# A change to a kernel

A Trainium2 kernel in raw Bass. Each change is traced through the code before it is run; then its result is given, and at the end why.

## The inputs

From the reference program:

~~~python
kernel_name = 'mk_gnn_resnorm_d4_gnn_r32_60a571'
~~~

The reference program's inputs, by name, type and shape:

~~~text
x: float32 [3125, 256]
src: int32 [53125]
dst: int32 [53125]
edge_weight: float32 [53125]
L0_gnn_W: float32 [256, 256]
L0_gnn_b: float32 [256]
L1_gnn_W_rel: float32 [256, 256]
L1_gnn_b_rel: float32 [256]
L1_gnn_W_root: float32 [256, 256]
L2_gnn_W: float32 [4, 256, 64]
L2_gnn_att: float32 [4, 128]
L3_gnn_W: float32 [256, 256]
L3_gnn_b: float32 [256]
~~~

## The kernel

This version passes the check below. Parts that the changes do not touch are left out, as marked.

~~~python
from collections import namedtuple
from contextlib import ExitStack
import numpy as np
import concourse.bass as bass
from concourse import mybir
ALU = mybir.AluOpType
ACT = mybir.ActivationFunctionType
AX_X = mybir.AxisListType.X
F32 = mybir.dt.float32
BF16 = mybir.dt.bfloat16
I32 = mybir.dt.int32
I16 = mybir.dt.int16
P = 128
WIN = 48
# ... lines 15 to 18 left out
BIG = 1e30
# ... lines 20 to 22 left out
PAN = 4
NPAN = P // PAN
HALF = NPAN // 2
QUAD = 4
PAIR = 2
# ... lines 28 to 34 left out
DLO, DHI = 64, 50
DB = COLS // HALF
NOWHERE = 4095
# ... lines 38 to 43 stand in the diff
    E = src.shape[0]
    H, _, F = w_att.shape
    EP = P
# ... lines 47 to 49 left out
    NT = -(-N // P)
    NPAD = NT * P
# ... lines 52 to 61 left out
    PARTS = 3
    ZG = H * FH + H + H * PARTS // 2
    ES, ED = H * FH, H * FH + H
# ... lines 65 to 68 left out
    SPARSE = list(range(1, NT - 1, 3))
    DENSE = [t for t in range(NT - 1) if t not in SPARSE]
    ND = len(DENSE)
    halves = [Block(t, at, cnt, WIDE) for t in SPARSE for at, cnt in ((0, TEN), (TEN, WIDE - TEN))]
    short = [Block(NT - 1, 0, SHORT, SHORT)]
    LAYER = len(halves) + 1
    blocks = short + halves + short + halves + halves + short
    before = [sum(b.cnt for b in blocks[0:q]) for q in range(len(blocks) + 1)]
# ... lines 77 to 80 left out
    def closes(q):
        return blocks[q].at + blocks[q].cnt == blocks[q].wide
    def placed(first, counts):
        after, q = {}, first
        for k, n in counts:
            after[k] = list(range(q, q + n))
            q += n
# ... lines 88 to 94 stand in the diff
    items0 = {}
    for k in range(ND + 1):
        items0[k] = completed(after0, k - 1) + DENSE[k:k + 1]
    order0 = [t for k in range(ND + 1) for t in items0[k]]
    order1 = [t for k in range(ND) for t in DENSE[k:k + 1] + completed(after1, k)]
    order3 = [t for k in range(ND) for t in DENSE[k:k + 1] + completed(after3, k)]
    place0, place1, place3 = ({t: m for m, t in enumerate(o)} for o in (order0, order1, order3))
    assert sorted(order0) == sorted(order1) == sorted(order3) == list(range(NT))
    def summed0(k):
        return [place0[t] for t in items0.get(k, [])]
    def turned1(k):
        return [place1[t] for t in DENSE[k - 1:k] + completed(after1, k - 1)] if k >= 1 else []
# ... lines 107 to 111 left out
    def slot_of(q, c):
        return c if q < LAYER else q % 2 * TEN + c
    slot_uses = [[sum(slot_of(p, d) == slot_of(q, c) for p in range(q) for d in range(blocks[p].cnt))
                  for c in range(blocks[q].cnt)] for q in range(len(blocks))]
    def landings(s, layers):
        return 16 * sum(slot_of(q, c) == s for q in range(layers * LAYER) for c in range(blocks[q].cnt))
    landed_before = [landings(2 * TEN - SLOTS + s, 2) for s in range(SLOTS)]
# ... lines 119 to 125 stand in the diff
            return ctx.enter_context(nc.sbuf_tensor(name, shape, dt))
        def sem(name):
            return ctx.enter_context(nc.semaphore(name))
# ... lines 129 to 138 left out
        ztab = nc.dram_tensor("attention_rows", (NPAD, ZG), F32, kind="Internal").ap()
        iota_w = sb("iota_w", [P, P])
# ... lines 141 to 168 left out
        far = sb("far", [P, 1])
# ... lines 170 to 183 left out
        big1 = sb("big1", [P, H * NPAD])
        big2 = sb("big2", [P, H * NPAD])
# ... lines 186 to 196 left out
        def carver(whole):
            at = [0]
            def carve(parts, *dims, dt=F32):
                n = int(np.prod(dims))
                words = n if dt in (F32, I32) else -(-n // 2)
                v = whole[0:parts, at[0]:at[0] + words]
                at[0] += words
                if dt != F32:
                    v = v.bitcast(dt)[:, 0:n]
                if len(dims) > 1:
                    names = "abcdef"[:len(dims)]
                    v = v.rearrange(f"p ({' '.join(names)}) -> p {' '.join(names)}", **dict(zip(names, dims)))
                return v
            return carve
        carve = carver(big1)
        y0p = carve(P, NT, 3, D, dt=BF16)
        ac = carve(P, NT, P, dt=BF16)
        carve = carver(big1)
# ... lines 215 to 233 left out
        dst_i = carve(EP, FULL + 1, KC, dt=I32)
        pad_i = carve(P, 2, WIDE, dt=I32)
        pad_w = carve(P, WIDE)
# ... lines 237 to 250 stand in the diff
        carve = carver(ring)
        wrel_r = carve(P, 2, D)
        wroot_r = carve(P, 2, D)
# ... lines 254 to 256 left out
        carve = carver(ring)
        stg = carve(P, SLOTS, H, P)
        carve = carver(ring)
        rows0 = carve(P, TEN, 3 * D, dt=BF16)
        iota2 = carve(P, P, PAIR, dt=BF16)
        digs = [carve(P, 5, HALF, dt=BF16) for _ in range(2)]
# ... lines 263 to 271 stand in the diff
        panel1 = carve(NPAN, 1)
        carve = carver(ring)
        carve(P, 2 * NPAD)
        zts = [carve(P, ZG)]
        carve = carver(work)
        oh = [(carve(P, HP, P, PAIR, dt=BF16), carve(P, HP, NT * PAN, PAIR, dt=BF16),
               carve(P, 3, HP, NT * PAN, PAIR, dt=BF16)) for _ in range(2)]
        carve = carver(work)
        ys = carve(P, DEPTH, D)
        within = carve(EP, GROUPS, KC)
        carve = carver(work)
# ... lines 283 to 296 left out
        banks = [ctx.enter_context(nc.psum_tensor(f"bank{i}", [P, 512], F32)) for i in range(8)]
        cnt_banks, w_banks, out_banks = banks[0:2], banks[2:4], banks[4:6]
# ... lines 299 to 308 left out
        dense_bank, sparse_bank = out_banks
        sparse1_banks, sparse3_banks = banks[2:4], banks[0:2]
        granules = banks[7][0:1, 3 * NPAN:3 * NPAN + NT]
# ... lines 312 to 318 stand in the diff
        s_const, s_dve = sem("s_const"), sem("s_dve")
        s_digits, s_dup = sem("s_digits"), sem("s_dup")
        s_gq, s_hist, s_histc, s_hT, s_colsum, s_colsumc, s_first, s_cur, s_nswb = (
            sem(f"s_{n}") for n in ("gq", "hist", "histc", "hT", "colsum", "colsumc", "first", "cur", "nswb"))
        s_srcs = sem("s_srcs")
        s_tab, s_flat, s_etab = sem("s_tab"), sem("s_flat"), sem("s_etab")
        s_gm, s_gmT, s_dg, s_bb, s_sweeps = (sem(f"s_{n}") for n in ("gm", "gmT", "dg", "bb", "sweeps"))
        s_onehots, s_cnt, s_deg, s_sqd, s_dinv = (sem(f"s_{n}") for n in ("onehots", "cnt", "deg", "sqd", "dinv"))
        s_wT, s_wTc, s_wz = sem("s_wT"), sem("s_wTc"), sem("s_wz")
        b_xT, b_xTc, b_h, b_y, b_p1, b_r1, b_p2, b_p3 = (
            sem(f"b_{n}") for n in ("xT", "xTc", "h", "y", "p1", "r1", "p2", "p3"))
        held = sem("held")
        c_gath, c_raw, c_next, c_off, c_T, c_dig, c_k, c_oh, c_quad, c_cnt, c_cev, c_wad, c_zero, c_dense = (
            sem(f"c_{n}") for n in ("gath", "raw", "next", "off", "T", "dig", "k", "oh", "quad", "cnt", "cev", "wad", "zero",
                                    "dense"))
        tiles = {n: sem(f"tile_{n}") for n in ("u", "mv", "std", "xn", "T", "xnT")}
        e0 = dict(tiles, base=0, **{n: sem(f"e0_{n}") for n in ("rr", "y", "res")})
        e1 = dict(tiles, base=NT, **{n: sem(f"e1_{n}") for n in ("dense", "z", "ed", "zc", "split", "res")})
        e2 = dict(tiles, base=2 * NT, **{n: sem(f"e2_{n}") for n in ("stg", "y", "z", "y3")})
        e3 = dict(tiles, base=3 * NT, **{n: sem(f"e3_{n}") for n in ("dense",)})
        a_loaded = [sem(f"a_loaded{s}") for s in range(4)]
        a_stored = [sem(f"a_stored{j}") for j in range(2)]
# ... lines 341 to 347 stand in the diff
            "shifted", "resc_ready", "prob_ready", "accmul")}
        gathered = rows_landed[2 * TEN - SLOTS:]
        idx_ready = sem("L2_idx_ready")
        edw_loaded = [sem(f"L2_edw_loaded{s}") for s in range(SLOTS)]
        slots1 = [aw[0], aw[1], ring_a[0], ring_a[1]]
        slots3 = [aw[0], aw[1], ring_a[1], ring_a[0]]
# ... lines 354 to 364 left out
        def tile_cols(t):
            return bass.ds(t * P, P)
        def blocks_done(n, q):
            return n * before[q + 1] + TEN
        def rounds_done(n, q, r):
            return n * before[q] + r * blocks[q].cnt + TEN
        def two_blocks_back(n, q, r):
# ... lines 372 to 382 stand in the diff
        @block.sync
        def _(sp):
            sp.wait_ge(s_pad, 1)
            def edges(a, d, extra, loaded):
                whole = bass.AP(d.tensor, d.offset, [[COLS, P - 1], [1, COLS + extra]])
# ... lines 388 to 416 left out
            sp.dma_start(etab[:, :], bass.AP(flat.tensor, 0, [[GRAN * FIELDS, ROWS + 1], [1, P * FIELDS]])).then_inc(s_etab, 16)
# ... lines 418 to 421 left out
            for b in range(0, NT, 5):
                sp.wait_ge(b_p3, b + 5)
                sp.dma_start(y0tab[b * P:(b + 5) * P, :].rearrange("(t p) f -> p t f", p=P),
                             y0p[:, b:b + 5].rearrange("p t j f -> p t (j f)")).then_inc(rows_stored[0], 16)
            sp.wait_ge(s_nswb, 1)
            nswb = sp.value_load(nswb_i[0:1, 0:1], min_val=1, max_val=MOST)
            sp.wait_ge(s_starts, 1)
# ... lines 429 to 440 stand in the diff
                        sp.dma_start(to[j][:, 0:b.cnt], part).then_inc(lists_loaded[j], 16)
                    if q < LAYER:
                        load(src_l0, esrc)
                        load(dst_l0, edst)
                    else:
                        load(src_l1, esrc)
                        load(dst_l1, edst)
                        load(w_l1, ew)
            def load_a(slot, k, s):
                sp.dma_start(slot.rearrange("p b d -> p (b d)"), atab[k]).then_inc(a_loaded[s], 16)
            def store_a(k):
                sp.wait_ge(c_wad, nswb * (QUADS * (k + 1)) + QUADS)
                sp.sem_inc(held, 1)
                sp.dma_start(atab[k], aw[k % 2].rearrange("p b d -> p (b d)")).then_inc(a_stored[k % 2], 16)
            def store_rows1(m):
                t = order0[m]
                sp.wait_ge(e0["y"], m + 1)
                sp.dma_start(y1tab[t * P:(t + 1) * P, :], ybuf[:, t, :]).then_inc(rows_stored[1], 16)
# ... lines 459 to 484 left out
            sp.sem_inc(held, 1)
            sp.wait_ge(s_srcs, 48)
            sp.dma_start(idx, src_all).then_inc(idx_ready, 16)
            def store_z(m):
                t = order1[m]
                sp.wait_ge(e1["split"], 5 * (m + 1))
                sp.wait_ge(e1["zc"], m + 1)
                sp.dma_start(ztab[t * P:(t + 1) * P, :], zts[m % 2]).then_inc(z_stored[m % 2], 16)
            for k in range(ND + 3):
                if 1 <= k < ND - 3:
                    sp.wait_ge(e1["dense"], k)
                    load_a(slots1[(k + 3) % 4], k + 3, (k + 3) % 4)
                for m in turned1(k - 2):
                    store_z(m)
                for q in after1.get(k + 1, []):
# ... lines 500 to 508 stand in the diff
                for g in range(GROUPS):
                    s = g % SLOTS
                    base = sp.value_load(base_i[0:1, g:g + 1], min_val=0, max_val=NPAD - WIN)
                    sp.wait_ge(y["ed_ps"], r * GROUPS + (g + 1))
                    for j in range(2):
                        sp.dma_start(edw[j * WIN:(j + 1) * WIN, s, j, :], ztab[bass.ds(base, WIN), ED:ZG]).then_inc(edw_loaded[s], 16)
            sp.wait_ge(y["added"], nsw * GROUPS + SLOTS)
            sp.sem_inc(held, 1)
            for k in range(3):
                load_a(slots3[k], k, k)
            for t in range(NT):
# ... lines 520 to 523 left out
                sp.dma_start(y3tab[t * P:(t + 1) * P, :], ybuf[:, t, :]).then_inc(rows_stored[2], 16)
# ... lines 525 to 532 left out
            for k in range(1, ND + 1):
                if k < ND - 3:
                    sp.wait_ge(e3["dense"], k)
# ... lines 536 to 546 left out
        def _(pool):
            G = nc.gpsimd
            G.iota(ident[:], [[1, P]], base=0, channel_multiplier=-1, allow_small_or_imprecise_dtypes=True)
            G.iota(iota2, [[1, P], [0, PAIR]], base=0, channel_multiplier=0,
# ... lines 551 to 556 stand in the diff
            nswb = pool.value_load(nswb_i[0:1, 0:1], min_val=1, max_val=MOST)
            pool.wait_ge(s_cur, 1)
            pool.wait_ge(s_etab, 16)
            pool.sem_inc(c_T, 1)
            pool.sem_inc(c_next, 1)
            def edge_rows(col, i):
                pool.wait_ge(c_T, i + 1)
                pool.wait_ge(c_next, i + 1)
                pool.sem_inc(held, 1)
                G.tensor_copy(cur1, cur[:, bass.ds(col, 1)]).then_inc(pool_col, 1)
                G.tensor_copy(panel1, panel[:, bass.ds(col, 1)]).then_inc(pool_col, 1)
                pool.wait_ge(pool_col, 3 * i + 2)
                pool.sem_inc(held, 1)
                G.indirect_dma_start(out=raw.rearrange("p e f -> p (e f)"), out_offset=None, in_=etab[:, :],
                                     in_offset=bass.IndirectOffsetOnAxis(ap=cur1[:, 0:1], axis=0)).then_inc(c_gath, 16)
                G.tensor_scalar(cur2, cur1, float(P // GRAN), float(DEAD), ALU.add, ALU.min).then_inc(pool_col, 1)
                pool.wait_ge(pool_col, 3 * i + 3)
                pool.sem_inc(held, 1)
                G.tensor_copy(cur[:, bass.ds(col, 1)], cur2).then_inc(c_next, 1)
                pool.wait_ge(c_gath, i * 16 + 16)
                pool.sem_inc(held, 1)
                G.tensor_scalar(off, raw[:, :, PID].bitcast(I16), panel1[:, 0:1], 256.0, ALU.is_equal,
                                ALU.mult).then_inc(c_off, 1)
# ... lines 580 to 586 stand in the diff
                        pool.wait_ge(chunk_done, two_blocks_back(nswb, q, r))
                    pool.sem_inc(held, 1)
                    for c in range(b.cnt):
                        s = slot_of(q, c)
                        if q < LAYER:
                            pool.wait_ge(chunk_done, slot0_free(nswb, q, c, r))
                            pool.sem_inc(held, 1)
                            G.indirect_dma_start(
                                out=rows0[:, s, :], out_offset=None, in_=y0tab[:, :],
                                in_offset=bass.IndirectOffsetOnAxis(ap=src_l0[j][:, c:c + 1], axis=0)).then_inc(rows_landed[s], 16)
                        else:
                            G.indirect_dma_start(
                                out=rows1[:, s, :], out_offset=None, in_=(y1tab if q < 2 * LAYER else y3tab)[:, :],
                                in_offset=bass.IndirectOffsetOnAxis(ap=src_l1[j][:, c:c + 1], axis=0)).then_inc(rows_landed[s], 16)
# ... lines 601 to 613 stand in the diff
            pool.sem_inc(held, 1)
            G.memset(big1[:, SPARSE_WORDS:], 0.0)
# ... lines 616 to 633 stand in the diff
                    pool.wait_ge(y["slot_free"], r * GROUPS + (g + 1))
                    pool.sem_inc(held, 1)
                    for c in range(KC):
                        G.indirect_dma_start(
# ... lines 638 to 640 left out
            pool.wait_ge(rows_stored[2], 16 * NT)
# ... lines 642 to 645 left out
        def _(act):
            S = nc.scalar
            act.wait_ge(s_digits, 1)
            S.copy(dlo, dlo_i)
            S.copy(dhi, dhi_i).then_inc(s_dup, 1)
# ... lines 651 to 679 left out
            def deviation(e, t):
                act.wait_ge(e["mv"], e["base"] + t + 1)
                S.activation(std[:, t % 2], mv[:, t % 2, 1:2], ACT.Sqrt, bias=epsc[:, :]).then_inc(e["std"], 1)
            def transposed(e, t, freed):
                act.wait_ge(e["T"], e["base"] + t + 1)
                if t >= 2:
                    act.wait_ge(freed, t - 1)
                S.copy(xnT[:, t % 2], xnT_bank.rearrange("p (k n) -> p k n", k=2)).then_inc(e["xnT"], 1)
# ... lines 688 to 692 left out
            for k in range(ND + 3):
# ... lines 694 to 702 left out
                relating, turning = summed0(k - 2), summed0(k - 1)
# ... lines 704 to 713 left out
            def attention_rows(k):
                act.wait_ge(e1["z"], k + 1)
                act.wait_ge(z_ones, 1)
                if k >= 2:
                    act.wait_ge(z_stored[k % 2], 16 * (k // 2))
                    act.wait_ge(e1["split"], 5 * (k - 1))
                zp = rr_bank[:, 0:ED + H]
                S.copy(edf[:, k % 2], zp[:, ED:ED + H]).then_inc(e1["ed"], 1)
# ... lines 722 to 743 stand in the diff
                def copy_hots(k):
                    i = r * GROUPS + k
                    act.wait_ge(y["hotT_ps"], i + 1)
                    act.wait_ge(y["ed_ps"], i + SLOTS)
                    S.copy(hotT[:], hotT_bank[:, :, 0:EP]).then_inc(y["hotT_ready"], 1)
                def penalties(k):
# ... lines 750 to 752 left out
                    S.activation(pen[:, k % 3].rearrange("p w c -> p c w"), hot16[:, k % SLOTS], ACT.Identity, bias=far[0:EP, :],
                                 scale=3 * BIG).then_inc(y["pen_ready"], 1)
                def exponentials(k):
# ... lines 756 to 758 left out
                    S.activation(resc[:, k % 3, :], dm[:, :], ACT.Exp).then_inc(y["resc_ready"], 1)
# ... lines 760 to 788 left out
        def _(dve):
# ... lines 790 to 803 left out
            link(V.memset(dstf[:, FULL:, :], BIG))
            V.memset(epsc[:], EPS)
            V.memset(keep[:, 1:], 1.0)
            V.memset(keep[:, 0:1], 0.0)
            V.memset(far[:], -3 * BIG)
# ... lines 809 to 814 stand in the diff
            V.tensor_copy(ident16[:], ident[:])
            dve.wait_ge(ld_dst, 48)
            d = dst_e[:, 0:COLS]
# ... lines 818 to 907 left out
            cnt = banks[0][0:DLO, 0:2 * NT].rearrange("p (t b) -> p b t", b=2)
# ... lines 909 to 960 left out
            def add_weights(t, i, q, r):
                dve.wait_ge(c_quad, i * QUADS + (q + 1))
                dve.wait_ge(c_wad, i * QUADS + (q + 1))
                part = aw[t % 2][:, :, q * QUAD * PAN:(q + 1) * QUAD * PAN]
# ... lines 965 to 970 left out
            def normalise(e, t, to):
                dve.wait_ge(e["std"], e["base"] + t + 1)
# ... lines 973 to 975 left out
            def sums0(m, k):
                t, u = order0[m], u2[:, m % 2, :]
                if t in dense_of:
                    dve.wait_ge(c_dense, nswb * (k + 1))
                    bank = dense_bank
                else:
                    dve.wait_ge(chunk_done, sparse_done(nswb, 0, t))
                    bank = sparse_bank
                V.scalar_tensor_tensor(out=u, in0=bank[:, 0:D], scalar=dinv[:, t:t + 1], in1=bias[:, 0, :],
                                       op0=ALU.mult, op1=ALU.add).then_inc(e0["u"], 1)
                dve.wait_ge(e0["u"], m + 1)
                link(V.scalar_tensor_tensor(out=u, in0=u, scalar=0.0, in1=x_sb[:, t, :], op0=ALU.max, op1=ALU.add))
                variance(e0, m)
            def residual(m):
# ... lines 990 to 1015 stand in the diff
                free_half(0, h, first=True)
                one_hot_code(h)
# ... lines 1018 to 1023 stand in the diff
                        dve.wait_ge(c_zero, k + 1)
                    else:
                        dve.wait_ge(a_stored[k % 2], 16 * (k // 2))
                    with dve.Fori(0, nswb) as r:
# ... lines 1028 to 1041 left out
                        one_hot_code(1)
                        one_hot_lo(1)
                        for j in range(3):
# ... lines 1045 to 1059 stand in the diff
            V.tensor_reduce(gmin[:], dstf[:], AX_X, ALU.min)
            link(V.scalar_tensor_tensor(out=within, in0=dstf[:], scalar=BIG / 2, in1=dstf[:], op0=ALU.is_lt, op1=ALU.mult))
            link(V.tensor_scalar(gmin[:], gmin[:], float(N), None, ALU.min))
# ... lines 1063 to 1079 left out
            def split(t):
                part = zts[t % 2][:, ED:ZG].bitcast(BF16).rearrange("p (j h) -> p j h", j=PARTS)
                dve.wait_ge(e1["ed"], t + 1)
                for j in range(PARTS):
                    left = edf[:, t % 2] if j == 0 else edr[:, j - 1]
                    V.tensor_copy(part[:, j, :], left).then_inc(e1["split"], 1)
                    if j < PARTS - 1:
                        dve.wait_ge(e1["split"], 5 * t + 2 * j + 1)
                        V.tensor_tensor(edr[:, j], left, part[:, j, :], ALU.subtract).then_inc(e1["split"], 1)
                        dve.wait_ge(e1["split"], 5 * t + 2 * j + 2)
            def with_bias(k):
                V.tensor_tensor(x_sb[:, k, :], x_sb[:, k, :], bias[:, 1, :], ALU.add).then_inc(e1["res"], 1)
            def sums1(m):
                t = order1[m]
                if t in dense_of:
                    dve.wait_ge(e1["dense"], dense_of[t] + 1)
                    bank = out_banks[dense_of[t] % 2]
                else:
                    dve.wait_ge(chunk_done, sparse_done(nswb, 1, t))
                    bank = sparse1_banks[sparse_order[1].index(t) % 2]
                dve.wait_ge(e1["res"], m + 1)
                V.tensor_tensor(u2[:, m % 2, :], bank[:, 0:D], x_sb[:, t, :], ALU.add).then_inc(e1["u"], 1)
                dve.wait_ge(e1["u"], NT + m + 1)
                variance(e1, m)
                normalise(e1, m, x_sb[:, t, :])
                if m + 1 < NT:
                    with_bias(order1[m + 1])
            with_bias(order1[0])
            for k in range(ND + 2):
                for t in completed(after1, k - 1):
# ... lines 1110 to 1119 stand in the diff
                    sweeps()
            dve.wait_ge(s_sweeps, 1)
            nsw = dve.value_load(nsw_i[0:1, 0:1], min_val=1, max_val=SWEEPS)
            def attention(r):
# ... lines 1124 to 1130 left out
                def one_hots(k):
                    dve.wait_ge(y["slot_free"], number(k) + 1)
                    V.tensor_tensor(hot16[:, k % SLOTS], window.unsqueeze(1).to_broadcast([EP, KC, WIN]),
                                    dstf[:, k, :].unsqueeze(2).to_broadcast([EP, KC, WIN]),
                                    ALU.is_equal).then_inc(y["hot_ready"], 1)
# ... lines 1136 to 1205 left out
                for g in range(-2, GROUPS + 2):
                    for part, k in ((masked, 0), (new_max, -1), (partition_max, 0), (max_change, -1), (one_hots, 2),
                                    (shifted, -1), (logits_ed, 1), (keep_max, -1), (logits_sum, 1), (group_max, 0),
                                    (logits_leaky, 1), (rescale, -2), (logits_zero, 1), (logits_done, 1),
                                    (add_sums, -2)):
# ... lines 1211 to 1217 stand in the diff
                            ALU.subtract).then_inc(y["relok"], 1)
            with dve.Fori(0, nsw) as r:
                V.tensor_scalar(base_i[:], base_f[:], float(NPAD - WIN), None, ALU.min).then_inc(y["based"], 1)
                dve.wait_ge(y["based"], r + 1)
                dve.wait_ge(y["relok"], r + 1)
                dve.sem_inc(held, 1)
                attention(r)
                V.tensor_scalar(dstf[:], dstf[:], float(WIN), None, ALU.subtract).then_inc(y["relok"], 1)
                V.tensor_scalar(base_f[:], base_f[:], float(WIN), None, ALU.add).then_inc(y["moved"], 1)
# ... lines 1227 to 1271 left out
        def _(pe):
            mm = nc.tensor.matmul
# ... lines 1274 to 1284 left out
            for c in range(CGRP):
                ins = mm(banks[5][0:NPAN, 0:NT], gq_lo[:, c, :], gq_hi[:, c, :], start=(c == 0), stop=(c == CGRP - 1),
                         skip_group_check=True)
# ... lines 1288 to 1366 left out
            def aggregate(i):
                pe.wait_ge(c_cev, i * QUADS + (QUADS + 2))
                for b in range(NT):
                    for j in range(3):
                        ins = mm(dense_bank[:, 0:D], ac[:, b, :], y0p[:, b, j, :], start=False, stop=False,
                                 skip_group_check=True)
                ins.then_inc(c_dense, 1)
            def turn_x_next(e, m, t):
                pe.wait_ge(e["xn"], e["base"] + m + 1)
                if m >= 1:
                    pe.wait_ge(e["xnT"], e["base"] + m)
                for k in range(2):
                    ins = T(xnT_bank[:, k * P:(k + 1) * P], x_sb[:, t, k * P:(k + 1) * P], ident[:, :])
                ins.then_inc(e["T"], 1)
# ... lines 1381 to 1388 left out
            def first_dense(items):
                for m in items:
                    t = order0[m]
                    pe.wait_ge(e0["y"], m + 1)
                    ins = mm(out_banks[0][:, 0:D], slots1[0][:, t, :], ybuf[:, t, :], start=(m == 0), stop=(m == NT - 1),
                             skip_group_check=True)
# ... lines 1395 to 1398 left out
            def scatter0(q):
                b = blocks[q]
                if opens(q):
# ... lines 1402 to 1404 left out
                    init0(sparse_bank, b.tile)
                with pe.Fori(0, nswb) as r:
                    pe.wait_ge(hot_made, nswb * q + r + 1)
# ... lines 1408 to 1414 stand in the diff
                b, order = blocks[q], sparse_order[v]
                j = order.index(b.tile)
                bank = pair[j % 2]
                if opens(q):
                    if j >= 2:
                        pe.wait_ge(e["u"], e["base"] + place[order[j - 2]] + 1)
# ... lines 1421 to 1427 stand in the diff
                        if e is e3 and s >= 2 * TEN - SLOTS:
                            landed = landed + nsw * landed_between[s - (2 * TEN - SLOTS)]
                        pe.wait_ge(rows_landed[s], landed)
                        mm(bank[:, 0:D], hot1[:, q % 2, c, :], rows1[:, s, :], start=False, stop=False,
                           skip_group_check=True).then_inc(chunk_done, 1)
            pe.wait_ge(b_p3, NT)
            pe.wait_ge(s_wTc, 2)
            pe.sem_inc(c_cev, 2)
            pe.sem_inc(c_wad, QUADS)
            pe.sem_inc(chunk_done, TEN)
            turn_fields(0, -1)
            for k in range(ND + 3):
                if k < ND:
                    if k >= 1:
                        pe.wait_ge(e0["u"], place0[DENSE[k - 1]] + 1)
# ... lines 1443 to 1451 left out
                relating, turning = summed0(k - 2), summed0(k - 1)
# ... lines 1453 to 1471 left out
            first_dense(range(summed0(ND - 2)[0], NT)).then_inc(e1["dense"], 1)
            def dense(k, bank, slots, yready, e, place, buffers, taken=0):
                s = k % 4
                pe.wait_ge(a_loaded[s], 16 * (k // 4 + 1 + (ND // 4 if e is e3 else 0)))
                if k >= buffers:
                    pe.wait_ge(e["u"], e["base"] + place[DENSE[k - buffers]] + 1)
                for b in range(taken, NT):
                    if k == 0:
                        pe.wait_ge(yready, b + 1)
                    ins = mm(bank[:, 0:D], slots[s][:, b, :], ybuf[:, b, :], start=(b == 0), stop=(b == NT - 1),
                             skip_group_check=True)
                ins.then_inc(e["dense"], 1)
            def attention_inputs(t):
                pe.wait_ge(e1["xnT"], NT + t + 1)
                if t >= 1:
                    pe.wait_ge(e1["zc"], t)
                for k in range(2):
# ... lines 1489 to 1496 stand in the diff
                    dense(k, out_banks[k % 2], slots1, e0["y"], e1, place1, 2)
                if k == 1:
                    pe.wait_ge(s_gm, 1)
# ... lines 1500 to 1514 left out
            def attention_products(r):
# ... lines 1516 to 1552 left out
                def stream(bank, times):
                    for _ in range(times):
                        mm(bank[0:32, :].rearrange("p (a b) -> p a b", a=4), ident16[:, 0:32], columns, start=True, stop=True,
                           skip_group_check=True)
# ... lines 1557 to 1648 left out
~~~

## The check

Each version is built for the chip and then run in the instruction-level simulator with its race detector on. The run must end, and the outputs must be finite and agree with the reference within bounds. A version can fail by a data race, a semaphore race, a deadlock, NaN or inf, wrong values, a read of memory that it has not written, or a refusal by the build. The simulator fills memory that was never written with NaN and refuses most reads of bytes that still belong to an earlier tile.

## Change 1, to the kernel above

~~~diff
--- before.py
+++ after.py
@@ -38,6 +38,7 @@
 WIDE = 18
 TEN = 10
 SHORT = 8
+LISTS = 3
 Block = namedtuple("Block", "tile at cnt wide")
 def gnn_program(nc, x, src, dst, edge_weight, w0, b0, w_rel, b_rel, w_root, w_att, att, w3, b3, out):
     N, D = x.shape
@@ -88,7 +89,7 @@
         assert q == first + LAYER
         return after
     after0 = placed(0, [(k, 1 + (k == ND - 1)) for k in range(ND)])
-    after1 = placed(LAYER, [(k, 1 + (k in (7, 12))) for k in range(1, ND)])
+    after1 = placed(LAYER, [(k, 1 + (k in (6, 9, 12))) for k in range(1, ND - 1)])
     after3 = placed(2 * LAYER, [(k, 1 + (k in (5, 8, 11, 13))) for k in range(3, ND)])
     def completed(after, k):
         return [blocks[q].tile for q in after.get(k, []) if closes(q)]
@@ -119,7 +120,7 @@
     landed_between = [16 * KC * len(range(s, GROUPS, SLOTS)) for s in range(SLOTS)]
     def list_loads(q):
         return 16 * (2 if q < LAYER else 3)
-    loads_before = [sum(list_loads(p) for p in range(q % 2, q, 2)) for q in range(len(blocks))]
+    loads_before = [sum(list_loads(p) for p in range(q % LISTS, q, LISTS)) for q in range(len(blocks))]
     ctx = ExitStack()
     with ctx:
         def sb(name, shape, dt=F32):
@@ -237,14 +238,15 @@
         carve = carver(big1)
         rows1 = carve(P, 2 * TEN, D)
         hot1 = carve(P, 2, TEN, P)
-        src_l1 = [carve(P, TEN, dt=I32) for _ in range(2)]
-        dst_l1 = [carve(P, TEN, dt=I32) for _ in range(2)]
-        w_l1 = [carve(P, TEN) for _ in range(2)]
+        src_l1 = [carve(P, TEN, dt=I32) for _ in range(LISTS)]
+        dst_l1 = [carve(P, TEN, dt=I32) for _ in range(LISTS)]
+        w_l1 = [carve(P, TEN) for _ in range(LISTS)]
         rel1 = [carve(P, TEN) for _ in range(2)]
-        SPARSE_WORDS = 2 * TEN * D + 2 * TEN * P + 8 * TEN
+        SPARSE_WORDS = 2 * TEN * D + 2 * TEN * P + (3 * LISTS + 2) * TEN
         ybuf = big2[:, 0:2 * NPAD].rearrange("p (t f) -> p t f", f=D)
         aw = [big2[:, (2 + j) * NPAD:(3 + j) * NPAD].rearrange("p (b d) -> p b d", b=NT) for j in range(2)]
         ring_a = [ring[:, j * NPAD:(j + 1) * NPAD].rearrange("p (b d) -> p b d", b=NT) for j in range(2)]
+        HALF_ROWS = NT // 2 * D
         acc_h = big1[:, :].rearrange("p (k n) -> p k n", k=H)
         runmax = big2[:, :].rearrange("p (k n) -> p k n", k=H)
         rows = ring[:, :].rearrange("p (s c z) -> p s c z", s=SLOTS, c=KC)
@@ -263,9 +265,11 @@
         raw = carve(NPAN, P, FIELDS, dt=BF16)
         off = carve(NPAN, P, dt=BF16)
         keep = carve(P, MOST)
-        hot0 = carve(P, TEN // PAIR, P, PAIR, dt=BF16)
-        src_l0 = [carve(P, TEN, dt=I32) for _ in range(2)]
-        dst_l0 = [carve(P, TEN, dt=I32) for _ in range(2)]
+        hot0 = carve(P, 2 * TEN // PAIR, P, PAIR, dt=BF16)
+        src_l0 = [carve(P, TEN, dt=I32) for _ in range(LISTS)]
+        dst_l0s = carve(P, LISTS * TEN, dt=I32)
+        dst_l0 = [dst_l0s[:, j * TEN:(j + 1) * TEN] for j in range(LISTS)]
+        first_node = carve(P, LAYER)
         rel0 = carve(P, TEN, dt=BF16)
         cur1 = carve(NPAN, 1, dt=I32)
         cur2 = carve(NPAN, 1, dt=I32)
@@ -312,7 +316,7 @@
         s_pad = sem("s_pad")
         s_elist, s_starts = sem("s_elist"), sem("s_starts")
         rows_stored = [sem(f"rows_stored{v}") for v in range(3)]
-        lists_loaded = [sem(f"lists_loaded{j}") for j in range(2)]
+        lists_loaded = [sem(f"lists_loaded{j}") for j in range(LISTS)]
         rows_landed = [sem(f"rows_landed{s}") for s in range(2 * TEN)]
         rel_ready, hot_made, chunk_done, pool_col = sem("rel_ready"), sem("hot_made"), sem("chunk_done"), sem("pool_col")
         ld_dst, ld_src, ld_ew, ld_dsti, ld_x, ld_wts = (sem(f"ld_{n}") for n in ("dst", "src", "ew", "dsti", "x", "wts"))
@@ -341,7 +345,7 @@
         z_stored = [sem(f"z_stored{j}") for j in range(2)]
         out_stored = [sem(f"out_stored{j}") for j in range(2)]
         z_ones = sem("z_ones")
-        acc_clear, cleared, edw_clear = sem("acc_clear"), sem("cleared"), sem("edw_clear")
+        acc_clear, cleared, edw_clear, half_read = sem("acc_clear"), sem("cleared"), sem("edw_clear"), sem("half_read")
         y = {n: sem(f"L2_{n}") for n in (
             "slot_free", "hot_ready", "added", "based", "moved", "relok", "pen_ready", "hotT_ps", "hotT_ready", "ed_ps", "lg",
             "val_ready", "vmax_ready", "vmaxT", "mg_ready", "mb", "mnew_ready", "dm_ready", "rm_ready",
@@ -372,11 +376,14 @@
             if q == 0:
                 return r * blocks[0].cnt + TEN
             return n * before[q - 1] + r * blocks[q].cnt + (r > 0) * (n * blocks[q - 1].cnt) + TEN
+        def three_blocks_back(n, q, r):
+            done = before[max(q - 2, 0)]
+            return n * done + r * blocks[q].cnt + (r > 0) * (n * (before[q] - done)) + TEN
         def slot0_free(n, q, c, r):
             other = min(blocks[q].cnt, blocks[max(q - 1, 0)].cnt)
             return rounds_done(n, q, r) - max(0, other - c - 1)
         def lists_here(n, q, r):
-            return n * loads_before[q] + r * list_loads(q) + list_loads(q)
+            return n * loads_before[q] + r * list_loads(q) + (list_loads(q) + 1)
         def sparse_done(n, v, t):
             return blocks_done(n, last_block[v, t])
         block = ctx.enter_context(nc.Block())
@@ -429,12 +436,12 @@
             sp.wait_ge(s_elist, 96)
             sp.wait_ge(s_wz, 1)
             def lists(q):
-                b, j = blocks[q], q % 2
+                b, j = blocks[q], q % LISTS
                 start = sp.value_load(starts[0:1, b.tile:b.tile + 1], min_val=0, max_val=CAP)
                 with sp.Fori(0, nswb) as r:
                     edge = start + r * (P * b.wide)
                     edge = (edge * (edge < CAP) + CAP * (edge >= CAP)).with_bounds(min_val=0, max_val=CAP)
-                    sp.wait_ge(chunk_done, two_blocks_back(nswb, q, r))
+                    sp.wait_ge(chunk_done, three_blocks_back(nswb, q, r))
                     sp.sem_inc(held, 1)
                     def load(to, table):
                         part = table[bass.ds(edge, P * b.wide)].rearrange("(p j) -> p j", j=b.wide)[:, b.at:b.at + b.cnt]
@@ -500,9 +507,9 @@
                     lists(q)
             sp.wait_ge(s_sweeps, 1)
             nsw = sp.value_load(nsw_i[0:1, 0:1], min_val=1, max_val=SWEEPS)
+            sp.wait_ge(edw_clear, 1)
             sp.wait_ge(z_stored[0], 16 * (NT - NT // 2))
             sp.wait_ge(z_stored[1], 16 * (NT // 2))
-            sp.wait_ge(edw_clear, 1)
             with sp.Fori(0, nsw) as r:
                 sp.wait_ge(y["based"], r + 1)
                 sp.sem_inc(held, 1)
@@ -551,6 +558,9 @@
                    allow_small_or_imprecise_dtypes=True)
             G.iota(iota_w[:], [[1, P]], base=0, channel_multiplier=0, allow_small_or_imprecise_dtypes=True)
             G.iota(panel[:], [[NPAN, NT]], base=0, channel_multiplier=1, allow_small_or_imprecise_dtypes=True)
+            G.iota(first_node[:, 1:].rearrange("p (t h) -> p t h", h=2), [[3 * P, len(SPARSE)], [0, 2]], base=SPARSE[0] * P,
+                   channel_multiplier=0, allow_small_or_imprecise_dtypes=True)
+            G.memset(first_node[:, 0:1], float((NT - 1) * P))
             G.iota(steps[:], [[WIN, SWEEPS]], base=WIN, channel_multiplier=0,
                    allow_small_or_imprecise_dtypes=True).then_inc(s_const, 1)
             pool.wait_ge(s_nswb, 1)
@@ -580,7 +590,7 @@
                 pool.wait_ge(c_off, i + 1)
                 G.tensor_tensor(raw[:, :, CODE], raw[:, :, CODE], off, ALU.add).then_inc(c_raw, 1)
             def gathers(q):
-                b, j = blocks[q], q % 2
+                b, j = blocks[q], q % LISTS
                 with pool.Fori(0, nswb) as r:
                     pool.wait_ge(lists_loaded[j], lists_here(nswb, q, r))
                     if q >= LAYER:
@@ -601,13 +611,14 @@
             for j in range(2):
                 G.memset(aw[j], 0.0).then_inc(c_zero, 1)
             edge_rows(DENSE[0], 0)
-            pool.wait_ge(rows_stored[0], 16 * (NT // 5))
-            pool.wait_ge(s_wz, 1)
             for k in range(ND):
                 this, following = DENSE[k], DENSE[min(k + 1, ND - 1)]
                 with pool.Fori(0, nswb) as r:
                     edge_rows((this + (r >= nswb - 1) * (following - this)).with_bounds(min_val=this, max_val=following)
                               if following > this else this, nswb * k + r + 1)
+                if k == 0:
+                    pool.wait_ge(rows_stored[0], 16 * (NT // 5))
+                    pool.wait_ge(s_wz, 1)
                 for q in after0[k]:
                     gathers(q)
             pool.wait_ge(c_dense, nswb * ND)
@@ -616,18 +627,22 @@
             pool.wait_ge(rows_stored[1], 16 * NT)
             for q in range(LAYER, 2 * LAYER):
                 gathers(q)
-            for j in range(2):
-                pool.wait_ge(e1["dense"], ND - 3 + j)
-                G.memset(aw[j].rearrange("p b d -> p (b d)"), -BIG).then_inc(cleared, 1)
             G.memset(edw.rearrange("p s j w -> p (s j w)"), 0.0).then_inc(edw_clear, 1)
-            pool.wait_ge(chunk_done, blocks_done(nswb, 2 * LAYER - 1))
+            last = 2 * LAYER - 1
+            pool.wait_ge(chunk_done, blocks_done(nswb, last - 1))
             pool.sem_inc(held, 1)
-            G.memset(big1[:, 0:SPARSE_WORDS], 0.0).then_inc(acc_clear, 1)
-            pool.wait_ge(z_stored[0], 16 * (NT - NT // 2))
-            pool.wait_ge(z_stored[1], 16 * (NT // 2))
+            G.memset(rows1[:, (last - 1) % 2 * TEN:((last - 1) % 2 + 1) * TEN, :], 0.0)
+            G.memset(hot1[:, (last - 1) % 2], 0.0)
+            pool.wait_ge(chunk_done, blocks_done(nswb, last))
+            pool.sem_inc(held, 1)
+            G.memset(rows1[:, last % 2 * TEN:(last % 2 + 1) * TEN, :], 0.0)
+            G.memset(hot1[:, last % 2], 0.0)
+            G.memset(big1[:, 2 * TEN * (D + P):SPARSE_WORDS], 0.0).then_inc(acc_clear, 1)
             pool.wait_ge(s_sweeps, 1)
             nsw = pool.value_load(nsw_i[0:1, 0:1], min_val=1, max_val=SWEEPS)
             pool.wait_ge(idx_ready, 16)
+            pool.wait_ge(z_stored[0], 16 * (NT - NT // 2))
+            pool.wait_ge(z_stored[1], 16 * (NT // 2))
             with pool.Fori(0, nsw) as r:
                 for g in range(GROUPS):
                     s = g % SLOTS
@@ -722,22 +737,41 @@
                 S.copy(zts[k % 2][:, ES:ED], zp[:, ES:ED])
                 S.copy(zts[k % 2][:, 0:H * FH].rearrange("p (h f) -> p h f", h=H)[:, :, 0:F],
                        zp[:, 0:H * FH].rearrange("p (h f) -> p h f", h=H)[:, :, 0:F]).then_inc(e1["zc"], 1)
+            def cleared_max(part):
+                words = part.shape[1]
+                S.activation(part, far[:].to_broadcast([P, words]), ACT.Copy, scale=1.0 / 3).then_inc(cleared, 1)
+            def half_max(j):
+                cleared_max(big2[:, j * HALF_ROWS:HALF_ROWS if j == 0 else 2 * NPAD])
             for k in range(ND + 2):
                 rowing, turning = turned1(k - 1), turned1(k)
                 for t in completed(after1, k - 1):
                     deviation(e1, place1[t])
-                for m in rowing[:1]:
+                for m in rowing[:1] if k < ND else []:
                     attention_rows(m)
-                for m in turning[:1]:
-                    transposed(e1, m, e1["z"])
-                for t in DENSE[k:k + 1]:
-                    deviation(e1, place1[t])
-                for m in rowing[1:]:
-                    attention_rows(m)
-                for m in turning[1:]:
-                    transposed(e1, m, e1["z"])
-            act.wait_ge(e1["dense"], ND)
-            S.activation(big2[:, 0:2 * NPAD], far[:].to_broadcast([P, 2 * NPAD]), ACT.Copy, scale=1.0 / 3).then_inc(cleared, 1)
+                if k == ND - 1:
+                    for m in rowing[1:]:
+                        attention_rows(m)
+                    for m in turning:
+                        transposed(e1, m, e1["z"])
+                        attention_rows(m)
+                    act.wait_ge(half_read, 1)
+                    half_max(0)
+                    deviation(e1, place1[DENSE[k]])
+                elif k < ND:
+                    for m in turning[:1]:
+                        transposed(e1, m, e1["z"])
+                    deviation(e1, place1[DENSE[k]])
+                    for m in rowing[1:]:
+                        attention_rows(m)
+                    for m in turning[1:]:
+                        transposed(e1, m, e1["z"])
+                    if k >= ND - 3:
+                        act.wait_ge(e1["dense"], k)
+                        cleared_max(aw[(k - 1) % 2].rearrange("p b d -> p (b d)"))
+                elif k == ND:
+                    transposed(e1, turning[0], e1["z"])
+                    attention_rows(turning[0])
+            half_max(1)
             act.wait_ge(s_sweeps, 1)
             nsw = act.value_load(nsw_i[0:1, 0:1], min_val=1, max_val=SWEEPS)
             with act.Fori(0, nsw) as r:
@@ -809,6 +843,9 @@
             V.memset(ones[:], 1.0)
             V.memset(wz[:], 0.0)
             V.memset(zero16[:], 0.0)
+            for j in range(LISTS):
+                dve.sem_inc(lists_loaded[j], 1)
+            V.memset(dst_l0s, NOWHERE)
             dve.wait_ge(s_const, 1)
             link(V.tensor_scalar(upper[:], ident[0:NPAN, 0:NPAN], 0.0, None, ALU.is_gt))
             link(V.tensor_scalar(ident[:], ident[:], 0.0, None, ALU.is_equal))
@@ -990,26 +1027,43 @@
                 t = order0[m]
                 dve.wait_ge(e0["y"], m + 1)
                 V.tensor_tensor(x_sb[:, t, :], rr_bank[:, 0:D], x_sb[:, t, :], ALU.add).then_inc(e0["res"], 1)
-            def relative(q, r, rel, dst_l):
-                b, j = blocks[q], q % 2
-                dve.wait_ge(lists_loaded[j], lists_here(nswb, q, r))
-                V.tensor_scalar(rel[:, 0:b.cnt], dst_l[j][:, 0:b.cnt], float(b.tile * P), None, ALU.subtract).then_inc(rel_ready, 1)
-                dve.wait_ge(rel_ready, nswb * q + r + 1)
-            def hots0(q):
-                b, pairs = blocks[q], blocks[q].cnt // PAIR
+            def hot_rows(to):
+                V.tensor_tensor(to, iota2.unsqueeze(1).to_broadcast([P, TEN // PAIR, P, PAIR]),
+                                rel0.rearrange("p (q c) -> p q c", q=TEN // PAIR).unsqueeze(2).to_broadcast(
+                                    [P, TEN // PAIR, P, PAIR]), ALU.is_equal).then_inc(hot_made, 1)
+            def first_hots0():
+                dve.wait_ge(lists_loaded[0], list_loads(0) + 1)
+                V.tensor_scalar(rel0, dst_l0[0], first_node[:, 0:1], None, ALU.subtract).then_inc(rel_ready, 1)
+                dve.wait_ge(rel_ready, 1)
+                hot_rows(hot0[:, 0:TEN // PAIR])
+            def next_hots0(q):
+                j, following = q % LISTS, (q + 1) % LISTS
                 with dve.Fori(0, nswb) as r:
-                    relative(q, r, rel0, dst_l0)
-                    dve.wait_ge(chunk_done, rounds_done(nswb, q, r))
-                    V.tensor_tensor(hot0[:, 0:pairs], iota2.unsqueeze(1).to_broadcast([P, pairs, P, PAIR]),
-                                    rel0[:, 0:b.cnt].rearrange("p (q c) -> p q c", q=pairs).unsqueeze(2).to_broadcast(
-                                        [P, pairs, P, PAIR]), ALU.is_equal).then_inc(hot_made, 1)
+                    last = r >= nswb - 1
+                    dve.wait_ge(lists_loaded[j], lists_here(nswb, q, r + 1 - last))
+                    at = j * TEN
+                    if q + 1 < LAYER:
+                        dve.wait_ge(lists_loaded[following], nswb * loads_before[q + 1] + last * list_loads(q + 1) + 1)
+                        at = (at + last * ((following - j) * TEN)).with_bounds(min_val=0, max_val=(LISTS - 1) * TEN)
+                    dve.wait_ge(chunk_done, rounds_done(nswb, q, r) + (1 - last) * blocks[q].cnt - last * (r * blocks[q].cnt))
+                    node = (q + last).with_bounds(min_val=q, max_val=q + 1) if q + 1 < LAYER else q
+                    half = (q % 2 + last * (1 - 2 * (q % 2))).with_bounds(min_val=0, max_val=1)
+                    dve.wait_ge(hot_made, nswb * q + r + 1)
+                    V.tensor_scalar(rel0, dst_l0s[:, bass.ds(at, TEN)], first_node[:, bass.ds(node, 1)], None,
+                                    ALU.subtract).then_inc(rel_ready, 1)
+                    dve.wait_ge(rel_ready, nswb * q + r + 2)
+                    hot_rows(hot0[:, bass.ds(half * (TEN // PAIR), TEN // PAIR)])
             def hots1(q):
                 b, j = blocks[q], q % 2
+                dst_l, w_l = dst_l1[q % LISTS], w_l1[q % LISTS]
                 with dve.Fori(0, nswb) as r:
-                    relative(q, r, rel1[j], dst_l1)
+                    dve.wait_ge(lists_loaded[q % LISTS], lists_here(nswb, q, r))
+                    V.tensor_scalar(rel1[j][:, 0:b.cnt], dst_l[:, 0:b.cnt], float(b.tile * P), None,
+                                    ALU.subtract).then_inc(rel_ready, 1)
+                    dve.wait_ge(rel_ready, nswb * q + r + 2)
                     dve.wait_ge(chunk_done, two_blocks_back(nswb, q, r))
                     for c in range(b.cnt):
-                        ins = V.tensor_scalar(hot1[:, j, c, :], iota_w[:], rel1[j][:, c:c + 1], w_l1[j][:, c:c + 1],
+                        ins = V.tensor_scalar(hot1[:, j, c, :], iota_w[:], rel1[j][:, c:c + 1], w_l[:, c:c + 1],
                                               ALU.is_equal, ALU.mult)
                     ins.then_inc(hot_made, 1)
             for h in range(2):
@@ -1018,6 +1072,7 @@
                 one_hot_lo(h)
                 for j in range(3):
                     weighted(0, h, j)
+            first_hots0()
             for k in range(ND + 3):
                 if k < ND:
                     if k < 2:
@@ -1045,15 +1100,14 @@
                             weighted(i + 1, 1, j)
                 for m in summed0(k - 1):
                     normalise(e0, m, x_sb[:, order0[m], :])
-                for m in summed0(k)[:-1] if k < ND else summed0(k):
+                for m in summed0(k):
                     sums0(m, k)
-                if k < ND:
-                    hots0(after0[k][0])
-                    sums0(summed0(k)[-1], k)
-                for m in summed0(k - 2):
+                for m in summed0(k - 2)[:1]:
                     residual(m)
-                for q in after0.get(k, [])[1:]:
-                    hots0(q)
+                for q in after0.get(k, []):
+                    next_hots0(q)
+                for m in summed0(k - 2)[1:]:
+                    residual(m)
             for zt in zts:
                 ins = V.memset(zt[:, 0:H * FH].rearrange("p (h f) -> p h f", h=H)[:, :, F], 1.0)
             ins.then_inc(z_ones, 1)
@@ -1110,10 +1164,14 @@
                     sums1(place1[t])
                 for q in after1.get(k, []):
                     hots1(q)
+                if k == ND - 1:
+                    for m in turned1(k - 1) + turned1(k):
+                        split(m)
                 for t in DENSE[k:k + 1]:
                     sums1(place1[t])
-                for m in turned1(k - 1):
-                    split(m)
+                if k != ND - 1 and k != ND:
+                    for m in turned1(k - 1):
+                        split(m)
                 if k == 1:
                     group_ranges()
                 elif k == 5:
@@ -1211,7 +1269,7 @@
                         if has(g + k):
                             part(g + k)
             link(V.tensor_copy(base_f[:], bmin[:]))
-            dve.wait_ge(cleared, 3)
+            dve.wait_ge(cleared, 4)
             dve.wait_ge(acc_clear, 1)
             V.tensor_copy(window, iota_w[0:EP, 0:WIN])
             V.tensor_tensor(dstf[:], dstf[:], base_f[0:EP, :].unsqueeze(2).to_broadcast([EP, GROUPS, KC]),
@@ -1408,7 +1466,7 @@
                     for c in range(b.cnt):
                         pe.wait_ge(rows_landed[slot_of(q, c)], nswb * (16 * slot_uses[q][c]) + r * 16 + 16)
                         for j in range(3):
-                            ins = mm(sparse_bank[:, 0:D], hot0[:, c // PAIR, :, c % PAIR], rows0[:, c, j * D:(j + 1) * D],
+                            ins = mm(sparse_bank[:, 0:D], hot0[:, q % 2 * (TEN // PAIR) + c // PAIR, :, c % PAIR], rows0[:, c, j * D:(j + 1) * D],
                                      start=False, stop=False, skip_group_check=True)
                         ins.then_inc(chunk_done, 1)
             def scatter1(q, e, v, place, pair, nsw=None):
@@ -1421,7 +1479,7 @@
                     mm(bank[:, 0:D].rearrange("p (a b) -> p a b", b=32), ident16[:, :],
                        zero16[:].unsqueeze(1).to_broadcast([P, D // 32, 32]), start=True, stop=False, skip_group_check=True)
                 with pe.Fori(0, nswb) as r:
-                    pe.wait_ge(hot_made, nswb * q + r + 1)
+                    pe.wait_ge(hot_made, nswb * q + r + 2)
                     for c in range(b.cnt):
                         s = slot_of(q, c)
                         landed = nswb * (16 * slot_uses[q][c]) + r * 16 + 16
@@ -1489,8 +1547,38 @@
                     ins = mm(rr_bank[:, 0:ED + H], xnT[:, t % 2, k, :], wz[:, k, :], start=(k == 0), stop=(k == 1))
                 ins.then_inc(e1["z"], 1)
             pe.wait_ge(s_wz, 1)
+            def last_dense():
+                k = ND - 1
+                feeding, turning = turned1(k - 1), turned1(k)
+                pe.wait_ge(a_loaded[k % 4], 16 * (k // 4 + 1))
+                pe.wait_ge(e1["u"], e1["base"] + place1[DENSE[k - 2]] + 1)
+                for b in range(NT):
+                    if b == 2:
+                        for m in feeding[1:]:
+                            attention_inputs(m)
+                    elif b in (4, 13):
+                        for m in turning[b // 13:b // 13 + 1]:
+                            turn_x_next(e1, m, order1[m])
+                    elif b in (8, 18):
+                        for m in turning[b // 18:b // 18 + 1]:
+                            attention_inputs(m)
+                    ins = mm(out_banks[k % 2][:, 0:D], slots1[k % 4][:, b, :], ybuf[:, b, :], start=(b == 0),
+                             stop=(b == NT - 1), skip_group_check=True)
+                    if b == NT // 2 - 1:
+                        ins.then_inc(half_read, 1)
+                ins.then_inc(e1["dense"], 1)
             for k in range(ND + 2):
                 feeding, turning = turned1(k - 1), turned1(k)
+                if k == ND - 1:
+                    for m in feeding[:1]:
+                        attention_inputs(m)
+                    last_dense()
+                    continue
+                elif k >= ND:
+                    for m in turning:
+                        turn_x_next(e1, m, order1[m])
+                        attention_inputs(m)
+                    continue
                 for m in feeding[:1]:
                     attention_inputs(m)
                 if 1 <= k < ND:
~~~

### Trace

**Step 1. The diff in order.**
- `LISTS = 3`: edge lists rotate over three buffers. `after1` doubles at k = 6, 9, 12 and ends at ND-2.
- `loads_before`, `lists_loaded`, `src_l*`, `dst_l*`, `w_l1`, `SPARSE_WORDS`: sized by three.
- `hot0` has two halves. `dst_l0s` is one view. `first_node` is new in the ring.
- `half_read` is a new semaphore; `three_blocks_back` and a `+1` in `lists_here`.
- SP and Pool: waits moved, `first_node` filled, `aw` clears removed, big1 clear split.
- Act: clears of big2 in four parts, with a new order at k = ND-1 and later.
- DVE: `first_hots0`, `next_hots0`, splits moved, `cleared` 4.
- PE: hot half index, `hot_made` +2, `last_dense`.

**Step 2. Sizes.** Table stores step by 5 and `after0` must sum to LAYER. NT = 25 gives 8 sparse tiles, LAYER = 17 and ND = 16, and `after0` counts 17. `after1`: k = 1..14 is 14, plus 3, is 17, so the assert holds. SPARSE_WORDS has 5120 + 2560 + 90 lists + 20 rel, and (9+2)*10 = 110 agrees.

**Step 3. List buffers.** Can SP overwrite a live list? For r = 0, `done = before[q-2]`: blocks to q-3 are finished, the last users of slot q%3. For r > 0 the target is n*before[q] + r*cnt + TEN, so rounds 0..r-1 are finished. A chunk follows its gather and its one-hot, so both list readers are finished.

**Step 4. The `+1`.** DVE adds 1 to each `lists_loaded`. A wait at 32+1 needs both DMAs' full 16 and that 1. For last = 0 the wait on `following` is n*loads_before+1, which may stand beside in-flight loads of q+1. Can those meet it instead? The earlier user q-2 of that slot was already waited for by DVE, and the 1 is DVE's own, so the count is reached by ordered increments.

**Step 5. Counts of `rel_ready` and `hot_made`.** `first_hots0` makes each 1. With n = 2: q=0,r=0 waits hot 1 and makes rel 2, hot 2; r=1 makes 3. PE for q=1,r=0 waits 2*1+0+1 = 3, which is right. Layer 0 ends at n*17+1, and layer 1 waits n*q+r+2 for both.

**Step 6. Hot halves.** Non-last: the wait is n*before[q]+(r+1)*cnt+TEN, so round r is consumed before its half is rewritten. Last: r*cnt is subtracted, leaving n*before[q]+TEN, so block q-1, the other half's user, is done. Block 16's last pass makes an unused extra half from slot 1. It writes `hot0` in the ring without being followed by a chunk. Could a `load_a` into ring_a meet it? The waits of those loads stand in left-out lines, so this remains open without a printed failure.

**Step 7. Operands of `next_hots0`.** `first_node[0]` = 24*128. The iota fills 16 entries: 128 + 384t, twice each. The last iota's `s_const` follows both fills on Pool, every core working its own partitions in order, and DVE waits for it. Columns 8 and 9 of short lists are NOWHERE from the memset or older data, and PE uses only b.cnt. The fp32 pointer scalar with int32 input is legal; `at` lies in 0..20 and `node` at most 16.

**Step 8. order1.** Entries per k: 12:(19,20), 13:(21), 14:(22,23), 15:(24). Splits: DVE k=14 takes 19,20; k=15 takes 21,22,23; k=16 none; k=17 takes 24. None is lost or doubled.

**Step 9. Cycle at k = 15?** PE: inputs(21), then the dense group.
- At b=4, turn(22) needs xn of 22, normalised by DVE at k=14.
- At b=8, inputs(22) needs zc ≥ 22, given by Act's rows(21).
- At b=13, turn(23) needs DVE's sums1(23), whose chunks come from block 33, hots at k=14. Act's deviation(23) comes first in its k=15.
- At b=18, inputs(23) needs zc ≥ 23. Act's rows(22) needs z_stored[0] ≥ 176 (m=20), stored at SP k=15 once k=14 work is done, and split ≥ 105, from k=14 work. Rows(23) needs split(21), which DVE runs after sums1(23) and before sums1(24).

`half_read` rises at b=11. Act waits for it after rows(23), and only then does deviation(24), while DVE's sums1(24) waits for dense 16. Nothing turns back. PE's scatters stand in left-out lines; `after1` has nothing at 15, so the `continue` drops none if they are keyed by k.

**Step 10. Clears of big2.** k=13 waits dense ≥ 13: dense 12 was the last in slot 0 = aw[0]. k=14: dense 13, slot 1 = aw[1]. The last loads, 14 and 15, go to ring_a. half_max(0) covers 12*256 = 3072 words, ybuf rows 0..11, read by matmul b=11. half_max(1) has lost its `e1["dense"]` wait. Is it covered? Act's transposed(24) waits e1.T ≥ 50, incremented by a PE transpose after all of last_dense; PE matmuls complete in program order. The y1tab stores' reads of ybuf precede Pool's layer-1 gathers through `rows_stored[1]`, hence PE. Four `cleared` increments match.

**Step 11. Clears of big1.** last = 33: after block 32, half 0 of rows1 and hot1; after 33, half 1 and the list words. Slots follow q%2*TEN, so halves match. Together with the tail memset, all words are covered before `acc_clear`. The `edw` memset now lacks the e1.dense waits; its carve is left out. Gathers to 33 already imply blocks to 31 consumed.

**Step 12. SP blocked in lists.** SP at k sits in lists(after1[k+1]). Consecutive double entries (8,9) make PE k=11 inputs(15) need z_stored(12), stored at SP k=11. The earlier schedule had the same shape at entries 7 and 8 with PE k=10, so the printed lines add no dependency kind. The new two-block steps 6, 9 and 12 meet single feeding entries 4, 7 and 10, and the rows whose stores those need (m = 3, 8 and 13) are stored before SP enters the lists of these steps.

**Step 13. DVE order in layer 0.** All sums0 and the first residual now precede the one-hots. If PE put scatter0(q)'s later rounds before the aggregate or relating product, DVE would wait for ever. DVE also now needs list q+1 before leaving block q. The PE and SP orders are in left-out lines, and no printed line shows a cycle.

**Step 14. PSUM.** last_dense interleaves only xnT_bank and rr_bank work with its own bank 5. The group starts once, after u of DENSE[13].

**Step 15. Weighing.** Every printed count and buffer closes. The residual risks are a layer-0 deadlock from the new DVE order, then a race of the extra last one-hot with a ring load. The riskiest new access is half_max(1), closed by `transposed(turning[0], e1["z"])`. The forecast is a pass.

Verdict before the run: it passes the check (chance of passing: 69 in 100).

### Result

The version was refused by the build.

~~~text
negative_wait: it waits on a semaphore against a negative constant, or a register that may be negative, for which a chip waits for ever: leave such a wait out: ['DVE_tmp_14620', 'DVE_tmp_14642', 'DVE_tmp_14804', 'DVE_tmp_14828', 'DVE_tmp_14992', 'DVE_tmp_15022', 'DVE_tmp_15194', 'DVE_tmp_15220', 'DVE_tmp_15390', 'DVE_tmp_15418', 'DVE_tmp_15590', 'DVE_tmp_156
loaded_wait: it waits on a semaphore against a value that is loaded from memory and that nothing bounds; a chip waits for ever on a negative one: load it with value_load(min_val=, max_val=), which asserts them, or wait against max(value, 0): ['DVE_tmp_14620', 'DVE_tmp_14642', 'DVE_tmp_14804', 'DVE_tmp_14828', 'DVE_tmp_14992', 'DVE_tmp_15022', 'DVE_tmp_15194', 'DVE_tmp_15220', 'DVE_tmp_15390', 'DVE_tmp_15418', 'DVE_tmp_15590', 'DVE_tmp_156
~~~

## Trying a fix

No step of the trace asked whether a wait's bound can be proved nonnegative. Both lines of the message, cut at DVE_tmp_156, list the same registers: DVE_tmp_14620 and DVE_tmp_14642, then further pairs. The pairs likely belong to two waits of each `next_hots0` block. The `chunk_done` wait subtracts `last * (r * blocks[q].cnt)`; the `lists_loaded[j]` wait subtracts `last` inside `r + 1 - last`. At run time neither goes below zero: on the last pass the `chunk_done` bound is `nswb * before[q] + TEN`. Bounding each term separately loses that cancellation. Printed waits that only add a comparison product, as in `two_blocks_back`, passed before. The repair must keep both values without subtraction, so a second comparison selects the non-last term. Other printed waits subtract only Python constants or nothing.

~~~diff
--- before.py
+++ after.py
@@ -1041,10 +1041,11 @@
                 with dve.Fori(0, nswb) as r:
                     last = r >= nswb - 1
-                    dve.wait_ge(lists_loaded[j], lists_here(nswb, q, r + 1 - last))
+                    more = nswb >= r + 2
+                    dve.wait_ge(lists_loaded[j], lists_here(nswb, q, r + more))
                     at = j * TEN
                     if q + 1 < LAYER:
                         dve.wait_ge(lists_loaded[following], nswb * loads_before[q + 1] + last * list_loads(q + 1) + 1)
                         at = (at + last * ((following - j) * TEN)).with_bounds(min_val=0, max_val=(LISTS - 1) * TEN)
-                    dve.wait_ge(chunk_done, rounds_done(nswb, q, r) + (1 - last) * blocks[q].cnt - last * (r * blocks[q].cnt))
+                    dve.wait_ge(chunk_done, nswb * before[q] + more * (r * blocks[q].cnt + blocks[q].cnt) + TEN)
                     node = (q + last).with_bounds(min_val=q, max_val=q + 1) if q + 1 < LAYER else q
                     half = (q % 2 + last * (1 - 2 * (q % 2))).with_bounds(min_val=0, max_val=1)
~~~

For a non-last pass `more` is 1, giving `r + 1` lists and `(r + 1) * cnt` chunks; for the last pass it is 0, giving the former bounds. Every term is now a nonnegative sum or product, so the refusal should go. The new risk is one more comparison per pass, with its registers. The simulator has not yet run this version, so a hidden race or deadlock in the new layer-0 order weighs more. Chance of passing: 72 in 100.

The patched version passed the check.

The run confirms that the build accepts the new targets and that the check passes; the patched version was not run on a chip. Both targets keep their values, so the program waits as before: the patch only quiets the refusal by making the bounds provable, and it gives up no part of the change. The two waits were patched together, so the run does not prove that `r + 1 - last` was refused. That target keeps a floor of zero even term by term, since `last` is at most 1; the lost cancellation concerns only the `chunk_done` wait. If the pairs of registers are these two waits, the builder did not use that floor; how it bounds a register is not printed. The message also offers `max(value, 0)`, so a target without subtraction is one repair and not the only one. No other printed wait needs the same repair.

## Why change 1 failed

The rule is the message's own: a wait target must be provably non-negative. The second line lists the same registers as far as it is printed; the load of `nswb` on the DVE stands in left-out lines, and the patch passed without touching it. `last` is 1 only at r = nswb-1, but taken term by term, with `last` and `r` unrelated, the subtracted product `last * (r * blocks[q].cnt)` has no such floor. Before the change, the waits in these places used `rounds_done` and `lists_here` with a plain `r`, sums of non-negative terms. The synchronisation was already right in arithmetic: the repair makes the bound provable and does not alter the order of events.

On a chip. The build refuses this version, so no program exists and nothing reaches a chip.

The trace in hindsight. Step 6 has the values right but leaves out one question. It took `- last * (r * blocks[q].cnt)` at its run-time value, "leaving n*before[q]+TEN", and did not ask what bound the builder could prove. Step 4 likewise checked the `+1` but not `r + 1 - last`. Step 7 checked operands and the ranges of `at` and `node`, yet drew nothing from the calls beside them: `.with_bounds(...)` stands on `at`, `node` and `half`, while the two subtracting wait targets have none. Step 15 went wrong: it listed only a deadlock and a race as residual risks and forecast a pass, without a refusal by the build among them.

In the earlier version `slot0_free` subtracts only a constant of at most 9, which `TEN` covers. The `chunk_done` target was the first printed one with a subtracted register product, a visible sign that its bound needed checking. That the checker refuses such a wait appears only in the message.

The extra last one-hot of step 6 and the new layer 0 order of step 13 remain in the patched version, which passed the check with them.

To carry over. When a change computes a semaphore wait target from registers, loop or loaded, with a subtraction, check the lower bound term by term as well as the true value. Terms that cancel only because a flag and the loop index are correlated can still be refused, as here.
